# A change to a kernel

A Trainium2 kernel in Tile for eight cores. Each change is traced through the code before it is run; then its result is given, and at the end why.

## The inputs

From the reference program:

~~~python
kernel_name = 'mk_prb_d1_jaxref_r4_b363d1'
_drawn_inputs = setup_float32
def setup_float32(seed: int=0):
    np.random.seed(seed)
    _w = jnp.asarray
    def _L0_attn_setup():
        import jax, jax.numpy as jnp
        import numpy as np
        BSZ, L, D, N = (2, 512, 256, 16)
        key = jax.random.key(0)
        ks = jax.random.split(key, 6)
        x = jax.random.normal(ks[0], (BSZ, L, D), dtype=jnp.float32)
        A = -0.5 - 0.5 * jax.random.uniform(ks[1], (D, N), dtype=jnp.float32)
        s = 1.0 / np.sqrt(D)
        W_delta = jax.random.normal(ks[2], (D, D), dtype=jnp.float32) * s
        delta_bias = jnp.zeros((D,), dtype=jnp.float32)
        W_B = jax.random.normal(ks[3], (D * N, D), dtype=jnp.float32) * s
        W_C = jax.random.normal(ks[4], (D * N, D), dtype=jnp.float32) * s
        return {'x': x, 'A': A, 'W_delta': W_delta, 'delta_bias': delta_bias, 'W_B': W_B, 'W_C': W_C}
    _L0_attn_in = _L0_attn_setup()
    def _L0_ffn_setup():
        import jax, jax.numpy as jnp
        import numpy as np
        E = 8
        K = 2
        D = 256
        P = 1024
        key = jax.random.key(0)
        ks = jax.random.split(key, 8)
        s = lambda fan_in: 1.0 / np.sqrt(fan_in)
        x = jax.random.normal(ks[0], (2, 512, D), dtype=jnp.float32)
        W1 = jax.random.normal(ks[1], (E, D, P), dtype=jnp.float32) * s(D)
        b1 = jax.random.normal(ks[2], (E, P), dtype=jnp.float32) * 0.01
        W2 = jax.random.normal(ks[3], (E, P, D), dtype=jnp.float32) * s(P)
        b2 = jax.random.normal(ks[4], (E, D), dtype=jnp.float32) * 0.01
        Wr = jax.random.normal(ks[5], (D, E), dtype=jnp.float32) * s(D)
        br = jax.random.normal(ks[6], (E,), dtype=jnp.float32) * 0.01
        return {'x': x, 'W1': W1, 'b1': b1, 'W2': W2, 'b2': b2, 'Wr': Wr, 'br': br}
    _L0_ffn_in = _L0_ffn_setup()
    _d = {'L0_attn_x': _L0_attn_in['x'], 'L0_attn_A': _L0_attn_in['A'], 'L0_attn_W_delta': _L0_attn_in['W_delta'], 'L0_attn_delta_bias': _L0_attn_in['delta_bias'], 'L0_attn_W_B': _L0_attn_in['W_B'], 'L0_attn_W_C': _L0_attn_in['W_C'], 'L0_ffn_W1': _L0_ffn_in['W1'], 'L0_ffn_b1': _L0_ffn_in['b1'], 'L0_ffn_W2': _L0_ffn_in['W2'], 'L0_ffn_b2': _L0_ffn_in['b2'], 'L0_ffn_Wr': _L0_ffn_in['Wr'], 'L0_ffn_br': _L0_ffn_in['br']}
    _x0 = _d['L0_attn_x']
    _d['L0_attn_x'] = jax.random.normal(jax.random.fold_in(jax.random.key(0), 1), (2, 2048, 256), dtype=_x0.dtype)
    del _x0
    return _d
def setup_float32(seed=0):
    import zlib
    import numpy as np
    out = dict(_drawn_inputs(seed))
    spreads = {'L0_attn_delta_bias': (0.0, 0.1)}
    factors = {'L0_ffn_b1': 38.052, 'L0_ffn_b2': 25.632, 'L0_ffn_br': 5.714}
    for name, (base, spread) in spreads.items():
        noise = np.random.default_rng([zlib.crc32(name.encode()), seed]).standard_normal(out[name].shape)
        drawn = base * np.exp(spread * noise) if base else spread * noise
        out[name] = jnp.asarray(drawn.astype(out[name].dtype))
    for name, factor in factors.items():
        out[name] = (out[name] * factor).astype(out[name].dtype)
    return out
def setup_inputs():
    return {k: jnp.asarray(v).astype(jnp.bfloat16) for k, v in setup_float32(0).items()}
~~~

## The kernel

This version passes the check below.

~~~python
import contextlib
import numpy as np
import ml_dtypes
from concourse import mybir, bass
BF = mybir.dt.bfloat16
F32 = mybir.dt.float32
I32 = mybir.dt.int32
U32 = mybir.dt.uint32
AF = mybir.ActivationFunctionType
ALU = mybir.AluOpType
AX = mybir.AxisListType
ET = mybir.EngineType
P = 128
NCH = 4
CH = 512
NJ = 8
E = 8
CAP = 192
PB = 1
EPS = 1e-5
GROUPS = [list(range(8))]
def input_shard_spec():
    q = ("core_b", "hbm")
    return {
        "L0_attn_x": ("core_a", None, None),
        "L0_attn_A": (q, None),
        "L0_attn_W_delta": (q, None),
        "L0_attn_delta_bias": (q,),
        "L0_attn_W_B": (q, None),
        "L0_attn_W_C": (q, None),
    }
def kernel(tc, ins, outs):
    nc = tc.nc
    x, A_d = ins["L0_attn_x"], ins["L0_attn_A"]
    Wd_d, db_d = ins["L0_attn_W_delta"], ins["L0_attn_delta_bias"]
    WB_d, WC_d = ins["L0_attn_W_B"], ins["L0_attn_W_C"]
    W1_d, b1_d, W2_d, b2_d = (ins["L0_ffn_" + k] for k in ("W1", "b1", "W2", "b2"))
    Wr_d, br_d = ins["L0_ffn_Wr"], ins["L0_ffn_br"]
    out = outs[0]
    nc.scalar.preload_act_table_set("natural_log_exp_and_others")
    q = nc.sync.partition_id() % 4
    ppid = nc.gpsimd.partition_id()
    pq, pb = ppid % 4, ppid // 4
    ident_d = nc.inline_tensor(np.eye(256, dtype=ml_dtypes.bfloat16), name="ident_c")
    cn = np.zeros((P, 3 * P + CAP), dtype=np.float32)
    cn[:, 0:P] = np.eye(P)
    cn[:, P:2 * P] = -np.eye(P)
    cn[:, 2 * P:3 * P] = np.triu(np.ones((P, P)), 1)
    cn[:, 3 * P:] = np.arange(CAP)[None, :]
    cn_d = nc.inline_tensor(cn.astype(ml_dtypes.bfloat16), name="cn_c")
    e1 = np.zeros((P, E, CAP), dtype=np.float32)
    for e in range(E):
        e1[e, e, :] = 1.0
    e1_d = nc.inline_tensor(e1.reshape(P, E * CAP).astype(ml_dtypes.bfloat16), name="e1_c")
    ybuf = nc.dram_tensor("ybuf", [E * CAP, 256], BF, kind="Internal")
    xbuf = nc.dram_tensor("xbuf", [E * CAP, 256], BF, kind="Internal")
    with contextlib.ExitStack() as st:
        cst = st.enter_context(tc.sbuf_pool(name="cst", bufs=1))
        wk = st.enter_context(tc.sbuf_pool(name="wk", bufs=2))
        ps = st.enter_context(tc.psum_pool(name="ps", bufs=1))
        def ptile(shape, dt, tag="m", bufs=3):
            return ps.tile(shape, dt, tag=tag, bufs=bufs, name=tag)
        xs = [cst.tile([P, 4, 256], BF, name=f"x{c}") for c in range(NCH)]
        def load_x(c, eng):
            eng.dma_start(out=xs[c][:], in_=x[0, c * CH:(c + 1) * CH, :].rearrange("(t p) d -> p t d", p=P))
        load_x(0, nc.sync)
        xo = cst.tile([P, 4, 256], BF, name="xo")
        nc.sync.dma_start(out=xo[:], in_=x[0, bass.ds(q * CH, CH), :].rearrange("(t p) d -> p t d", p=P))
        eps = cst.tile([P, 1], F32, name="eps")
        nc.vector.memset(eps[:], EPS)
        ones = cst.tile([P, CH], BF, name="ones")
        nc.vector.memset(ones[:], 1.0)
        dbr = cst.tile([P, P], BF, name="dbr")
        nc.vector.memset(dbr[:], 0.0)
        con = cst.tile([P, 3 * P + CAP], BF, name="con")
        nc.scalar.dma_start(out=con[:], in_=cn_d[:, :])
        ident, nident, triu, iota = (con[:, 0:P], con[:, P:2 * P], con[:, 2 * P:3 * P], con[:, 3 * P:])
        wdr = cst.tile([64, 256], BF, name="wdr")
        nc.scalar.dma_start(out=wdr[:], in_=Wd_d[:, :])
        wBr = wk.tile([P, NJ, 256], BF, tag="r4", bufs=2, name="wBr")
        wCr = wk.tile([P, NJ, 256], BF, tag="r4", bufs=2, name="wCr")
        Ab = cst.tile([P, NJ], BF, name="Ab")
        sel2 = cst.tile([P, 64], BF, name="sel2")
        selh = cst.tile([P, 2, 64], BF, name="selh")
        half = [slice(0, 64), slice(64, 128)]
        for nh in range(2):
            nc.gpsimd.dma_start(out=Ab[half[nh], :], in_=A_d[:, nh * 8:nh * 8 + 8])
        for nh in range(2):
            nc.gpsimd.dma_start(out=dbr[0:1, half[nh]], in_=db_d[:].rearrange("(a b) -> a b", a=1))
        wr = cst.tile([P, 2, 8], BF, name="wr")
        nc.gpsimd.dma_start(out=wr[:], in_=Wr_d[:, :].rearrange("(t p) e -> p t e", p=P))
        brb = cst.tile([P, 8], BF, name="brb")
        nc.gpsimd.dma_start(out=brb[:], in_=br_d[:].rearrange("(a e) -> a e", a=1).to_broadcast([P, 8]))
        for wt, wd in ((wBr, WB_d), (wCr, WC_d)):
            for nh in range(2):
                nc.sync.dma_start(out=wt[half[nh], :, :], in_=wd[:, :].rearrange("(d h j) k -> h d j k", h=2, j=NJ)[nh])
        nc.gpsimd.dma_start(out=selh[:], in_=ident_d[:, :].rearrange("(t p) c -> p t c", p=P)[:, :, bass.ds(pq * 64, 64)])
        load_x(1, nc.sync)
        load_x(2, nc.sync)
        load_x(3, nc.sync)
        for nh in range(2):
            nc.gpsimd.dma_start(out=sel2[half[nh], :], in_=ident_d[0:64, 0:64])
        b2t = cst.tile([8, 256], BF, name="b2t")
        nc.gpsimd.dma_start(out=b2t[:], in_=b2_d[:, :])
        b1t = cst.tile([P, 1024], BF, name="b1t")
        nc.gpsimd.memset(b1t[:], 0.0)
        nc.gpsimd.dma_start(out=b1t[0:E, :], in_=b1_d[:, :])
        b1b = cst.tile([64, P], BF, name="b1b")
        nc.sync.dma_start(out=b1b[:], in_=b1_d[:, :].rearrange("e (c p) -> (e c) p", p=P))
        b1T = cst.tile([P, 64], F32, name="b1T")
        e1t = cst.tile([P, 2, CAP], BF, name="e1t")
        nc.sync.dma_start(out=e1t[:].rearrange("a b c -> a (b c)"), in_=e1_d[:, 0:2 * CAP])
        WBUF = 3
        def load_w(e):
            w = wk.tile([P, 4096], BF, tag="w12", bufs=WBUF, name="w12")
            w1 = w[:, 0:2048].rearrange("p (t f) -> p t f", t=2)
            w2 = w[:, 2048:4096].rearrange("p (t f) -> p t f", t=8)
            nc.sync.dma_start(out=w1, in_=W1_d[e].rearrange("(t p) f -> p t f", p=P))
            nc.sync.dma_start(out=w2, in_=W2_d[e].rearrange("(t p) f -> p t f", p=P))
            return w1, w2
        g = cst.tile([P, 2, 4, 256], BF, name="g")
        nc.gpsimd.memset(g[:], 0.0)
        nc.sync.dma_start(out=xbuf[0:1024, :].rearrange("(p f) d -> p f d", p=P), in_=g[:].rearrange("p a b d -> p (a b) d"))
        nc.sync.dma_start(out=xbuf[1024:1536, :].rearrange("(p f) d -> p f d", p=P), in_=g[:, 0])
        NS = mybir.DependencyInfo(mybir.DependencyClass.NoSync, mybir.DependencyReason.DATA)
        cur, prev = [], []
        TABLED = (AF.Exp, AF.Ln, AF.Gelu_apprx_tanh)
        def chain(r):
            if cur:
                tc.add_manual_dep(r.ins, cur[0].ins.name, NS, reason="act tables")
            else:
                for a in prev:
                    tc.add_manual_dep(r.ins, a.ins.name, NS, reason="act tables")
            cur.append(r)
        def next_table():
            prev[:] = cur
            cur.clear()
        def act(o, i, f, **kw):
            r = nc.scalar.activation(o, i, f, **kw)
            if f in TABLED:
                chain(r)
            return r
        def act_copy(o, i):
            return nc.scalar.activation(o, i, AF.Copy)
        def dve_copy(o, i):
            return nc.vector.tensor_copy(o, i)
        mvs, rss = {}, {}
        def st(xt, tag):
            st6 = wk.tile([P, 4, 6], F32, tag="st6", name="st6")
            mvs[tag] = cst.tile([P, 4, 2], F32, name=f"mv{tag}")
            rss[tag] = cst.tile([P, 4], F32, name=f"rs{tag}")
            for tb in range(4):
                nc.vector.bn_stats(out=st6[:, tb, :], in_=xt[:, tb, :])
            for tb in range(4):
                nc.vector.bn_aggr(out=mvs[tag][:, tb, :], in_=st6[:, tb, :])
        def rstd(tag):
            act(rss[tag][:], mvs[tag][:, :, 1], AF.Ln, bias=eps[:, 0:1])
            act(rss[tag][:], rss[tag][:], AF.Exp, scale=-0.5)
        def nm(xt, xn, tag):
            mv, rs = mvs[tag], rss[tag]
            for tb in range(4):
                nc.vector.tensor_scalar(xn[:, tb, :], xt[:, tb, :], mv[:, tb, 0:1], rs[:, tb:tb + 1],
                                  op0=ALU.subtract, op1=ALU.mult)
        def transpose_chunk(xn, dst, copy):
            for kt in range(2):
                pt = ptile([P, CH], BF)
                for tb in range(4):
                    nc.tensor.transpose(pt[:, tb * P:(tb + 1) * P], xn[:, tb, kt * P:(kt + 1) * P], ident)
                copy(dst[:, kt, :], pt[:])
        xnT = [cst.tile([P, 2, CH], BF, name=f"xnT{c}") for c in range(NCH)]
        xd = [cst.tile([P, CH], BF, name=f"xd{c}") for c in range(NCH)]
        dl = [cst.tile([P, CH], F32, name=f"dl{c}") for c in range(NCH)]
        Af = cst.tile([P, NJ], F32, name="Af")
        rA = cst.tile([P, NJ], F32, name="rA")
        wdT = cst.tile([P, 2, P], BF, name="wdT")
        wBT = cst.tile([P, 2, NJ, P], BF, name="wBT")
        wCT = cst.tile([P, 2, NJ, P], BF, name="wCT")
        sel = cst.tile([P, 2, P], BF, name="sel")
        for nh in range(2):
            nc.gpsimd.tensor_copy(sel[:, :, nh * 64:nh * 64 + 64], selh[:])
        xno = cst.tile([P, 4, 256], BF, name="xno")
        xoT = wk.tile([P, 2, CH], BF, tag="oT", bufs=1, name="xoT")
        rw = cst.tile([P, 4, 8], F32, name="rw")
        acc = cst.tile([P, 4, 256], F32, name="acc")
        mo = cst.tile([P, 4, 256], BF, name="mo")
        wts = cst.tile([P, 2, 4], F32, name="wts")
        posf = cst.tile([P, 4, 8], F32, name="posf")
        maskf = cst.tile([P, 4, 8], F32, name="maskf")
        idx = cst.tile([P, 2, 4], U32, name="idx")
        fl = cst.tile([1, 1], I32, name="fl")
        def wd_prep():
            pt = ptile([P, 2, 64], BF)
            for kt in range(2):
                nc.tensor.transpose(pt[:, kt, :], wdr[:, kt * P:(kt + 1) * P], ident[0:64, 0:64])
            for nh in range(2):
                act_copy(wdT[:, :, nh * 64:nh * 64 + 64], pt[:])
        def b1_prep():
            pt = ptile([P, 64], BF)
            nc.tensor.transpose(pt[:], b1b[:], ident[0:64, 0:64])
            dve_copy(b1T[:], pt[:])
        def a_prep():
            nc.vector.tensor_copy(Af[:], Ab[:])
            nc.vector.reciprocal(rA[:], Af[:])
        def w_scale():
            for j in range(NJ):
                nc.vector.tensor_scalar(wBr[:, j, :], wBr[:, j, :], rA[:, j:j + 1], None, op0=ALU.mult)
        def w_prep(gq, which):
            wr_, wT_ = ((wBr, wBT), (wCr, wCT))[which]
            for kt in range(2):
                pt = ptile([P, 4, P], BF)
                for i in range(4):
                    nc.tensor.transpose(pt[:, i, :], wr_[:, gq * 4 + i, kt * P:(kt + 1) * P], ident)
                (act_copy if kt else dve_copy)(wT_[:, kt, gq * 4:gq * 4 + 4, :], pt[:])
        pms = {}
        def tr(c):
            pts = []
            for kt in range(2):
                pt = ptile([P, CH], BF)
                for tb in range(4):
                    nc.tensor.transpose(pt[:, tb * P:(tb + 1) * P], xs[c][:, tb, kt * P:(kt + 1) * P], ident)
                pts.append(pt)
            pms[c] = pts
        def tr_ev(c):
            for kt in range(2):
                act_copy(xnT[c][:, kt, :], pms[c][kt][:])
        def dmm(c):
            pm = ptile([P, CH], F32)
            for kt in range(2):
                nc.tensor.matmul(pm[:], wdT[:, kt, :], xnT[c][:, kt, :], start=kt == 0, stop=False)
            nc.tensor.matmul(pm[:], dbr[:], ones[:], start=False, stop=True)
            px = ptile([P, CH], F32)
            for kt in range(2):
                nc.tensor.matmul(px[:], sel[:, kt, :], xnT[c][:, kt, :], start=kt == 0, stop=kt == 1)
            pms[c] = (pm, px)
        zcs = {}
        def sp(c):
            pm, px = pms[c]
            zc = wk.tile([P, CH], F32, tag="zc", bufs=1, name="zc")
            act(zc[:], pm[:], AF.Abs)
            act(zc[:], zc[:], AF.Exp, scale=-1.0)
            act(zc[:], zc[:], AF.Ln, bias=1.0)
            act_copy(xd[c][:], px[:])
            zcs[c] = zc
        def dlt(c):
            nc.vector.scalar_tensor_tensor(dl[c][:], pms[c][0][:], 0.0, zcs[c][:], op0=ALU.max, op1=ALU.add)
        Abar = {}
        def expo(c, js):
            for j in js:
                t = wk.tile([P, CH], F32, tag="Abar", bufs=19, name="Abar")
                act(t[:], dl[c][:], AF.Exp, scale=Af[:, j:j + 1])
                Abar[c, j] = t[:]
        tiles = [(c, j) for c in range(NCH) for j in range(NJ)]
        NT = len(tiles)
        pBC, BCs, ws, us, hfs, vs, ys, hprev = {}, {}, {}, {}, {}, {}, {}, {}
        def t_bc(i):
            if not 0 <= i < NT:
                return
            c, j = tiles[i]
            pBC[i] = ptile([P, 2, CH], F32, "BC", 2)
            for k, wT in enumerate((wBT, wCT)):
                for kt in range(2):
                    nc.tensor.matmul(pBC[i][:, k, :], wT[:, kt, j, :], xnT[c][:, kt, :], start=kt == 0, stop=kt == 1)
        def t_ev(i):
            if not 0 <= i < NT:
                return
            BCs[i] = wk.tile([P, 2, CH], BF, tag="BC", bufs=4, name="BC")
            act_copy(BCs[i][:], pBC.pop(i)[:])
            ws[i] = wk.tile([P, CH], BF, tag="w", bufs=4, name="w")
            nc.gpsimd.tensor_tensor(ws[i][:], BCs[i][:, 0, :], xd[tiles[i][0]][:], op=ALU.mult)
        def t_u(i):
            if not 0 <= i < NT:
                return
            us[i] = wk.tile([P, CH], F32, tag="u", bufs=2, name="u")
            nc.vector.scalar_tensor_tensor(us[i][:], Abar[tiles[i]], 1.0, ws.pop(i)[:], op0=ALU.subtract, op1=ALU.mult)
        def t_scan(i):
            if not 0 <= i < NT:
                return
            c, j = tiles[i]
            init = 0.0 if c == 0 else hprev[j][:, 0:1]
            hf = wk.tile([P, CH], BF, tag="hf", bufs=3, name="hf")
            nc.vector.tensor_tensor_scan(hf[:], Abar[c, j], us.pop(i)[:], init, op0=ALU.mult, op1=ALU.add)
            if c < NCH - 1:
                hl = wk.tile([P, 1], BF, tag=f"hl{j}", bufs=2, name="hl")
                nc.gpsimd.tensor_copy(hl[:], hf[:, CH - 1:CH])
                hprev[j] = hl
            hfs[i] = hf
        def t_v(i):
            if not 0 <= i < NT:
                return
            vs[i] = wk.tile([P, CH], BF, tag="v", bufs=3, name="v")
            nc.vector.tensor_tensor(vs[i][:], hfs.pop(i)[:], BCs.pop(i)[:, 1, :], op=ALU.mult)
        def t_ys(i):
            if not 0 <= i < NT:
                return
            c, j = tiles[i]
            if j == 0:
                ys[c] = ptile([P, 4, 64], F32, "ys", 1)
            v = vs.pop(i)
            for tb in range(4):
                nc.tensor.matmul(ys[c][:, tb, :], v[:, tb * P:(tb + 1) * P], sel2[:],
                                 start=(j == 0 and tb == 0), stop=(j == NJ - 1 and tb == 3), skip_group_check=True)
        def bc(ap, ax, shape):
            return ap.unsqueeze(ax).to_broadcast(shape)
        S3 = [P, 4, 8]
        def router():
            V = nc.vector
            mvo, rso = mvs["o"], rss["o"]
            pcs = ptile([P, 8], F32)
            for kt in range(2):
                nc.tensor.matmul(pcs[:], ones[:, 0:P], wr[:, kt, :], start=kt == 0, stop=kt == 1)
            cs = cst.tile([P, 8], F32, name="cs")
            V.tensor_copy(cs[:], pcs[:])
            psc = ptile(S3, F32)
            for tb in range(4):
                for kt in range(2):
                    nc.tensor.matmul(psc[:, tb, :], xoT[:, kt, tb * P:(tb + 1) * P], wr[:, kt, :],
                                     start=kt == 0, stop=kt == 1)
            yield
            sc = cst.tile(S3, F32, name="sc")
            V.tensor_tensor(sc[:], bc(cs[:], 1, S3), bc(mvo[:, :, 0], 2, S3), op=ALU.mult)
            V.tensor_tensor(sc[:], psc[:], sc[:], op=ALU.subtract)
            V.tensor_tensor(sc[:], sc[:], bc(rso[:], 2, S3), op=ALU.mult)
            V.tensor_tensor(sc[:], sc[:], bc(brb[:], 1, S3), op=ALU.add)
            m8 = cst.tile(S3, F32, name="m8")
            i8 = cst.tile(S3, U32, name="i8")
            for tb in range(4):
                V.max(out=m8[:, tb, :], in_=sc[:, tb, :])
                V.max_index(out=i8[:, tb, :], in_max=m8[:, tb, :], in_values=sc[:, tb, :])
            dd = cst.tile([P, 4], F32, name="dd")
            V.tensor_tensor(dd[:], m8[:, :, 1], m8[:, :, 0], op=ALU.subtract)
            yield
            act(dd[:], dd[:], AF.Exp)
            i2 = cst.tile([P, 4, 2], F32, name="i2")
            V.tensor_copy(i2[:], i8[:, :, 0:2])
            oh = cst.tile([P, 2, 4, 8], F32, name="oh")
            for k in range(2):
                V.tensor_tensor(oh[:, k], bc(iota[:, 0:8], 1, S3), bc(i2[:, :, k], 2, S3), op=ALU.is_equal)
            V.tensor_tensor(maskf[:], oh[:, 0], oh[:, 1], op=ALU.add)
            mb = cst.tile(S3, BF, name="mb")
            V.tensor_copy(mb[:], maskf[:])
            pp = ptile([P, 5, 8], F32)
            for tb in range(4):
                for t2 in range(tb):
                    nc.tensor.matmul(pp[:, tb, :], ones[:, 0:P], mb[:, t2, :], start=t2 == 0, stop=False)
                nc.tensor.matmul(pp[:, tb, :], triu, mb[:, tb, :], start=tb == 0, stop=True)
            for tb in range(4):
                nc.tensor.matmul(pp[:, 4, :], ones[:, 0:P], mb[:, tb, :], start=tb == 0, stop=tb == 3)
            V.tensor_scalar(wts[:, 0, :], dd[:], 1.0, None, op0=ALU.add)
            V.reciprocal(wts[:, 0, :], wts[:, 0, :])
            V.tensor_tensor(wts[:, 1, :], wts[:, 0, :], dd[:], op=ALU.mult)
            yield
            V.tensor_copy(posf[:], pp[:, 0:4, :])
            e192 = cst.tile([P, 8], F32, name="e192")
            V.tensor_scalar(e192[:], iota[:, 0:8], float(CAP), None, op0=ALU.mult)
            sl = cst.tile(S3, F32, name="sl")
            V.tensor_scalar(sl[:], posf[:], CAP - 0.5, 4096.0, op0=ALU.is_gt, op1=ALU.mult)
            V.tensor_tensor(sl[:], sl[:], posf[:], op=ALU.add)
            V.tensor_tensor(sl[:], sl[:], bc(e192[:], 1, S3), op=ALU.add)
            rk = cst.tile([P, 2, 4, 8], F32, name="rk")
            sf = cst.tile([P, 2, 4], F32, name="sf")
            for k in range(2):
                V.tensor_tensor(rk[:, k], oh[:, k], sl[:], op=ALU.mult)
            V.tensor_reduce(out=sf[:], in_=rk[:], axis=AX.X, op=ALU.add)
            V.tensor_copy(idx[:], sf[:])
            yield
            fm = cst.tile([1, 1], F32, name="fm")
            V.tensor_reduce(out=fm[:], in_=pp[0:1, 4, :], axis=AX.X, op=ALU.max)
            V.tensor_copy(fl[:], fm[:])
            for k in range(2):
                V.tensor_tensor(rk[:, k], oh[:, k], bc(wts[:, k, :], 2, S3), op=ALU.mult)
            V.tensor_tensor(rw[:], rk[:, 0], rk[:, 1], op=ALU.add)
            rwb = cst.tile(S3, BF, name="rwb")
            V.tensor_copy(rwb[:], rw[:])
            prT = ptile([8, CH], BF)
            for tb in range(4):
                nc.tensor.transpose(prT[:, tb * P:(tb + 1) * P], rwb[:, tb, :], ident)
            yield
            rT = cst.tile([8, CH], BF, name="rT")
            V.tensor_copy(rT[:], prT[:])
            pys = []
            for hp in range(2):
                py = ptile([P, 2, 256], F32)
                for t2 in range(2):
                    tb = hp * 2 + t2
                    nc.tensor.matmul(py[:, t2, :], rT[:, tb * P:(tb + 1) * P], b2t[:], start=True, stop=True)
                pys.append(py)
            yield
            for hp in range(2):
                V.tensor_tensor(acc[:, hp * 2:hp * 2 + 2, :], pys[hp][:], xo[:, hp * 2:hp * 2 + 2, :], op=ALU.add)
        xeT = {}
        hT = {}
        wts_e = {}
        xg = {}
        sc_first = []
        def dispatch(tbs):
            for tb in tbs:
                for k in range(2):
                    r = nc.gpsimd.indirect_dma_start(xbuf[:, :], bass.IndirectOffsetOnAxis(idx[:, k, tb:tb + 1], 0),
                                                     xno[:, tb, :], None, bounds_check=E * CAP - 1, oob_is_err=False)
                    for f in sc_first:
                        tc.declare_no_dep(r.ins, f.ins, reason="rows of two scatters are distinct")
                    sc_first.append(r)
        def fetch():
            xv = xbuf[:, :].rearrange("(e s) d -> s e d", s=CAP)
            xg["m"] = cst.tile([P, 8, 256], BF, name="xgm")
            xg["z"] = cst.tile([P, 4, 256], BF, name="xgz")
            nc.sync.dma_start(out=xg["m"][:], in_=xv[0:P])
            for h in range(2):
                nc.sync.dma_start(out=xg["z"][h * 64:h * 64 + 64], in_=xv[P:CAP, h::2, :])
        pgs, phs, pas = {}, {}, {}
        def g_pe(pr):
            pgs[pr] = []
            for kt in range(2):
                pg = ptile([P, 2, CAP], BF)
                ks = slice(kt * P, kt * P + P)
                for h in range(2):
                    nc.tensor.transpose(pg[:, h, 0:P], xg["m"][:, 2 * pr + h, ks], ident)
                nc.tensor.transpose(pg[:, :, P:CAP], xg["z"][:, pr, ks], ident)
                pgs[pr].append(pg)
        def g_ev(pr):
            t = wk.tile([P, 2, 2 * CAP], BF, tag="xeT", bufs=2, name="xeT")
            for kt in range(2):
                dve_copy(t[:, kt, :], pgs[pr][kt][:].rearrange("p a b -> p (a b)"))
            xeT[pr] = t
            hT[pr] = wk.tile([P, 2, 8, CAP], BF, tag="hT", bufs=2, name="hT")
            for e in (2 * pr, 2 * pr + 1):
                wts_e[e] = load_w(e)
        def u_pe(e, f2):
            pr, h = e // 2, e % 2
            w1 = wts_e[e][0]
            ph = ptile([P, 2, CAP], F32)
            for i in range(2):
                f = f2 * 2 + i
                if pr < PB:
                    nc.tensor.matmul(ph[:, i, :], b1t[:, f * P:(f + 1) * P], e1t[:, e, :], start=True, stop=False)
                for kt in range(2):
                    nc.tensor.matmul(ph[:, i, :], w1[:, kt, f * P:(f + 1) * P], xeT[pr][:, kt, h * CAP:(h + 1) * CAP],
                                     start=pr >= PB and kt == 0, stop=kt == 1)
            phs[e, f2] = ph
        def u_act(e, f2):
            ph, dst = phs.pop((e, f2)), hT[e // 2]
            if e // 2 < PB:
                act(dst[:, e % 2, f2 * 2:f2 * 2 + 2, :], ph[:], AF.Gelu_apprx_tanh)
            else:
                for i in range(2):
                    f = f2 * 2 + i
                    act(dst[:, e % 2, f, :], ph[:, i, :], AF.Gelu_apprx_tanh, bias=b1T[:, e * 8 + f:e * 8 + f + 1])
        def d_main(pr, h):
            if h == 0:
                pas[pr] = (ptile([P, 2, 256], F32), wk.tile([P, 3, 256], BF, tag="ya", bufs=2, name="ya"))
            w2 = wts_e[2 * pr + h][1]
            for f in range(8):
                nc.tensor.matmul(pas[pr][0][:, h, :], hT[pr][:, h, f, 0:P], w2[:, f, :], start=f == 0, stop=f == 7)
        def d_rest(pr):
            pa, ya = pas[pr]
            act_copy(ya[:, 0:2, :], pa[:])
            pz = ptile([P, 256], F32)
            for h in range(2):
                w2 = wts_e[2 * pr + h][1]
                for f in range(8):
                    nc.tensor.matmul(pz[h * 64:h * 64 + 64, :], hT[pr][:, h, f, P:CAP], w2[:, f, :], start=f == 0, stop=f == 7)
            pas[pr] = (pz, ya)
            nc.sync.dma_start(out=yv[0:P, 2 * pr:2 * pr + 2, :], in_=ya[:, 0:2, :])
        def d_out(pr):
            pz, ya = pas[pr]
            act_copy(ya[:, 2, :], pz[:])
            for h in range(2):
                nc.sync.dma_start(out=yv[P:CAP, 2 * pr + h, :], in_=ya[h * 64:h * 64 + 64, 2, :])
        yv = ybuf[:, :].rearrange("(e s) d -> s e d", s=CAP)
        def combine(tb):
            for k in range(2):
                nc.gpsimd.indirect_dma_start(g[:, k, tb, :], None, ybuf[:, :],
                                             bass.IndirectOffsetOnAxis(idx[:, k, tb:tb + 1], 0),
                                             bounds_check=E * CAP - 1, oob_is_err=False)
            t = wk.tile([P, 256], F32, tag="cmb", name="cmb")
            nc.vector.scalar_tensor_tensor(t[:], g[:, 0, tb, :], wts[:, 0, tb:tb + 1], acc[:, tb, :],
                                           op0=ALU.mult, op1=ALU.add)
            nc.vector.scalar_tensor_tensor(mo[:, tb, :], g[:, 1, tb, :], wts[:, 1, tb:tb + 1], t[:],
                                           op0=ALU.mult, op1=ALU.add)
        def dense_if_overflow():
            flag = nc.values_load(fl[:], engines=[ET.PE, ET.Activation, ET.DVE, ET.SP], min_val=0, max_val=512)
            with tc.If(flag > CAP):
                nc.vector.tensor_scalar(wts[:], wts[:], 0.0, None, op0=ALU.mult)
                oT = wk.tile([P, 2, CH], BF, tag="oT", bufs=1, name="oT")
                transpose_chunk(xno, oT, dve_copy)
                for e in range(E):
                    w1, w2 = load_w(e)
                    for hf in range(2):
                        hd = wk.tile([P, 8, 256], BF, tag="hT", bufs=2, name="hd")
                        for f in range(8):
                            ph = ptile([P, 256], F32)
                            for kt in range(2):
                                nc.tensor.matmul(ph[:], w1[:, kt, f * P:(f + 1) * P], oT[:, kt, hf * 256:hf * 256 + 256],
                                                 start=kt == 0, stop=kt == 1)
                            nc.scalar.activation(hd[:, f, :], ph[:], AF.Gelu_apprx_tanh, bias=b1T[:, e * 8 + f:e * 8 + f + 1])
                        for t2 in range(2):
                            tb = hf * 2 + t2
                            py = ptile([P, 256], F32)
                            for f in range(8):
                                nc.tensor.matmul(py[:], hd[:, f, t2 * P:(t2 + 1) * P], w2[:, f, :], start=f == 0, stop=f == 7)
                            nc.vector.scalar_tensor_tensor(acc[:, tb, :], py[:], rw[:, tb, e:e + 1], acc[:, tb, :],
                                                           op0=ALU.mult, op1=ALU.add)
        mx = cst.tile([P, 4, 64], BF, name="mx")
        EV = cst.tile([P, NCH - 1, 4, 8, 64], BF, name="EV")
        ev3 = wk.tile([P, 4, 8, 64], BF, tag="r4", bufs=2, name="ev3")
        NL = NCH - 1
        def gather(dst, src, pat):
            with tc.collective(replica_groups=GROUPS, shared_outs=[dst], sems=1) as cc:
                (recv,) = cc.sems
                inc = cc.remote_dma_broadcast_einops(dst, src, remote_sem=recv, repeat=pat)
                cc.wait_inc(recv, inc, acquire=[dst])
        def gather_y(c):
            yo = wk.tile([P, 4, 64], BF, tag="yo", name="yo")
            act_copy(yo[:], ys[c][:])
            gather(EV[:, c], yo[:], "R p t f -> S p t R f")
        def exchange_moe(tb):
            Mall = wk.tile([P, 8, 256], BF, tag="w12", bufs=WBUF, name="Mall")
            gather(Mall[:], mo[:, tb, :], "R p f -> S p R f")
            mv_ = Mall[:].rearrange("p (b c) (q d) -> p b c q d", b=2, q=4)
            nc.gpsimd.tensor_copy(mx[:, tb, :], mv_[:, bass.ds(pb, 1), NL, bass.ds(pq, 1), :])
            ev = EV[:, :, tb].rearrange("p c (b q) d -> p c b (q d)", b=2)
            nc.vector.tensor_tensor(ev, ev, Mall[:].rearrange("p (b c) d -> p c b d", b=2)[:, 0:NL], op=ALU.add)
            for b in range(2):
                nc.sync.dma_start(out=out[b, 0:NL * CH, :].rearrange("(c t p) d -> t p c d", p=P, t=4)[tb], in_=ev[:, :, b, :])
        def finish_last():
            yo = wk.tile([P, 4, 64], BF, tag="yo", name="yo")
            nc.vector.tensor_tensor(yo[:], ys[NL][:], mx[:], op=ALU.add)
            gather(ev3[:], yo[:], "R p t f -> S p t R f")
            for b in range(2):
                nc.sync.dma_start(
                    out=out[b, NL * CH:, :].rearrange("(t p) (q d) -> p t q d", p=P, q=4),
                    in_=ev3[:, :, 4 * b:4 * b + 4, :])
        R = router()
        def up_steps(pr):
            r = []
            last = None
            for e in (2 * pr, 2 * pr + 1):
                for f2 in range(4):
                    def step(e=e, f2=f2, last=last):
                        u_pe(e, f2)
                        if last:
                            u_act(*last)
                    r.append(step)
                    last = (e, f2)
            r.append(lambda last=last: u_act(*last))
            return r
        def down_steps(pr):
            return [lambda: d_main(pr, 0), lambda: d_main(pr, 1), lambda: d_rest(pr), lambda: d_out(pr)]
        def startup():
            st(xs[0], 0)
            rstd(0)
            wd_prep()
            a_prep()
            transpose_chunk(xo, xoT, act_copy)
            nm(xs[0], xs[0], 0)
            tr(0)
            st(xo, "o")
            tr_ev(0)
            dmm(0)
            next(R, None)
            rstd("o")
            w_scale()
            sp(0)
            next(R, None)
            w_prep(0, 0)
            dlt(0)
            nm(xo, xno, "o")
            w_prep(0, 1)
            next(R, None)
            t_bc(0)
            expo(0, (0, 1))
            next(R, None)
            t_ev(0)
            t_bc(1)
            t_ev(1)
            t_u(0)
            next(R, None)
            dispatch((0,))
            expo(0, (2, 3))
            t_bc(2)
            w_prep(1, 0)
            w_prep(1, 1)
            expo(0, (4, 5, 6, 7))
        A = {
            0: [b1_prep, lambda: dispatch((1,)), lambda: st(xs[1], 1), lambda: rstd(1), lambda: next(R, None)],
            1: [lambda: dispatch((2,)), lambda: nm(xs[1], xs[1], 1), lambda: tr(1), lambda: next(R, None)],
            2: [lambda: dispatch((3,)), fetch, lambda: tr_ev(1), lambda: dmm(1), lambda: st(xs[2], 2), lambda: rstd(2)],
            3: [lambda: sp(1), lambda: dlt(1), lambda: next(R, None)],
            4: [lambda: expo(1, (0, 1)), lambda: st(xs[3], 3), lambda: rstd(3), lambda: nm(xs[2], xs[2], 2)],
            5: [lambda: expo(1, (2, 3, 4)), lambda: tr(2), lambda: tr_ev(2)],
            6: [lambda: dmm(2), lambda: expo(1, (5, 6, 7)), lambda: sp(2), lambda: dlt(2)],
            7: [lambda: g_pe(0), lambda: g_ev(0)],
        }
        up0 = up_steps(0)
        A[8] = [next_table] + up0[0:3] + [lambda: nm(xs[3], xs[3], 3)]
        A[9] = up0[3:6]
        A[10] = up0[6:9] + [lambda: tr(3), lambda: tr_ev(3)]
        dn0 = down_steps(0)
        A[11] = [next_table, lambda: chain(nc.scalar.preload_act_table_set("natural_log_exp_and_others")),
                 lambda: dmm(3), lambda: expo(2, (0, 1)), dn0[0], lambda: sp(3), lambda: dlt(3)]
        A[12] = [lambda: expo(2, (2, 3, 4, 5)), dn0[1]]
        A[13] = [lambda: expo(2, (6, 7)), dn0[2], lambda: expo(3, (0, 1)), dn0[3]]
        A[14] = [lambda: expo(3, (2, 3, 4)), lambda: g_pe(1), lambda: g_ev(1)]
        A[15] = [lambda: expo(3, (5, 6, 7))]
        steps = []
        for pr in (1, 2, 3):
            u = up_steps(pr)
            if pr == 1:
                steps.append(next_table)
            steps += u
            if pr < 3:
                steps += [lambda pr=pr: g_pe(pr + 1), lambda pr=pr: g_ev(pr + 1)]
            steps += down_steps(pr)
        S0, S1 = 16, 25
        for k, f in enumerate(steps):
            A.setdefault(S0 + k * (S1 - S0) // len(steps), []).append(f)
        A.setdefault(S1, []).append(dense_if_overflow)
        for tb in range(4):
            A.setdefault(S1 + 1 + tb, []).append(lambda tb=tb: (combine(tb), exchange_moe(tb)))
        with contextlib.nullcontext():
            startup()
            for i in range(NT + 2):
                if i >= NJ + 1 and i % NJ == 1 and i < NT:
                    gather_y(i // NJ - 1)
                if i >= 1:
                    t_bc(i + 2)
                todo = A.get(i, [])
                for f in todo[:len(todo) // 2]:
                    f()
                t_ev(i + 2)
                t_scan(i)
                t_u(i + 1)
                t_v(i)
                for f in todo[len(todo) // 2:]:
                    f()
                t_ys(i - 1)
            finish_last()
~~~

## The check

Each version is built for the chip and then run in the instruction-level simulator with its race detector on. The run must end, and the outputs must be finite and agree with the reference within bounds. A version can fail by a data race, a semaphore race, a deadlock, NaN or inf, wrong values, a read of memory that it has not written, or a refusal by the build. The simulator fills memory that was never written with NaN and refuses most reads of bytes that still belong to an earlier tile. Tile gives a tile its slot at its first write; tiles of one tag take their slots in the order in which the code first writes them, while other ready work may be reordered; a deadlock over slots is found when the kernel is built.

## Change 1, to the kernel above

~~~diff
--- before.py
+++ after.py
@@ -611,7 +611,7 @@
             if pr < 3:
                 steps += [lambda pr=pr: g_pe(pr + 1), lambda pr=pr: g_ev(pr + 1)]
             steps += down_steps(pr)
-        S0, S1 = 16, 25
+        S0, S1 = 16, 22
         for k, f in enumerate(steps):
             A.setdefault(S0 + k * (S1 - S0) // len(steps), []).append(f)
         A.setdefault(S1, []).append(dense_if_overflow)
~~~

### Trace

1. The diff has one hunk: `S0, S1 = 16, 25` becomes `16, 22`. It alters the slot index of every entry of `steps`, the slot of `dense_if_overflow` (25 to 22), and the slots of `combine(tb), exchange_moe(tb)` (26..29 to 23..26). Buffers reached through these include `w12`, `hT`, `xeT`, `ya`, PSUM tag `m`, `ybuf`, `acc`, `wts`, `g`, `mo`, `mx`, `EV`. No shape, tag or buffer count is altered.

2. Distribution of `steps`. `up_steps` gives 9 entries (8 steps and a trailing `u_act`) and `down_steps` gives 4. Pair 1: 1 + 9 + 2 + 4 = 16. Pair 2: 15. Pair 3: 13. The total is 44. Slots are `16 + k*6//44`: k=0 gives 16, k=22 gives 19, k=43 gives 16 + 258//44 = 21. All land before slot 22, in list order. The last `d_out(3)` at 21 precedes `combine(0)` at 23, so every `ybuf` row is written in code before the indirect reads.

3. Do the denser slots upset table order or tiles? The `next_table` of pair 1 is still at k=0, slot 16, and the last Exp group is `A[15]`'s `expo(3, (5, 6, 7))`. Exps therefore still all precede the Gelus. Each `load_w` comes from `g_ev`, whose position relative to its `u_pe` uses is unchanged. In tag `m`, each step still allocates and drains in the same list order: `last` keeps two `ph` tiles, and `d_main` keeps `pa` until `d_rest` copies it. Between these come no new `m` tiles, because `t_bc` uses tag `BC` and `t_ys` uses tag `ys`. No slot cycle appears.

4. Does `dense_if_overflow` at 22 see its operands? `fl`, `rw`, `acc` and `wts` come from the router, whose `next(R, None)` calls end at slot 3. The router has seven segments divided by six yields; startup calls it five times, and slots 0, 1 and 3 supply three more, so it is exhausted. `b1T` is written at slot 0. This closes.

5. Exchange slots against `gather_y`. The gather line is `if i >= NJ + 1 and i % NJ == 1 and i < NT: gather_y(i // NJ - 1)`. With NJ = 8 and NT = 32 it fires at i=9 (c=0), i=17 (c=1) and i=25 (c=2). Each writes `EV[:, c]` by `gather(EV[:, c], yo[:], ...)`. No other line writes `EV` before `exchange_moe`: there is no memset.

6. Which parts of `EV` does `exchange_moe` read? `ev = EV[:, :, tb].rearrange(...)` covers all NCH-1 = 3 chunks, and `nc.vector.tensor_tensor(ev, ev, Mall..., op=ALU.add)` reads them in place. Before the change, tb=0 ran at slot 26, after i=25, so all three were in place. Now tb=0 runs at i=23 and tb=1 at i=24.

7. Trip by hand, i=23: `todo` has one entry and `len(todo)//2` is 0, so it runs after `t_v(23)`. At that point `EV[:, 0]` and `EV[:, 1]` have been gathered, while `EV[:, 2]` has not. Even `ys[2]` is unfinished, since `t_ys(23)` (c=2, j=7) runs at the end of i=24. The add reads `EV[:, 2, 0]`, which is 8*64 = 512 bf16 per partition, with no writer. At i=24 the same holds for `EV[:, 2, 1]`. At i=25 the gather precedes tb=2, and tb=3 at 26 is also served.

8. Could reordering repair it? Dependencies follow code order: the read comes first and the gather becomes a write after it. The later `gather_y(2)` is held behind the add and the output DMA, so the scheduler cannot supply the data. `EV` is a `cst` tile with bufs=1 and its own name, first written by `gather_y(0)`, so nothing earlier lent it finite values. The bytes of chunk 2 are memory never written, filled with NaN.

9. What follows: the sum for chunk 2 goes by `out[b, 0:NL * CH, :]` into rows 1024..1535 for tb=0 and 1, in both batches, and is not stored again. If the read itself were let through, NaN would stand in the output.

10. Remaining places: `mx[:, tb, :]` is still written for all tb by slot 26, before `finish_last`. The gather order is the same in every core's program, so no peer waits differently.

11. Weighing: the single fault is certain on every schedule. The vector add at slot 23 reads `EV[:, 2, 0]` before `gather_y(2)` at 25. The forecast is a failure at that read of unwritten memory; NaN as the reported symptom is the close alternative.

Verdict before the run: it reads memory that it has not written, or goes out of bounds (chance of passing: 3 in 100).

### Result

The version read memory that it had not written, or went out of bounds.

~~~text
concourse.bass_interp.WorkerFailure: Worker process crashed during simulation: 1 (exit code 1), 2 (exit code 1), 4 (exit code 1), 5 (exit code 1), 6 (exit code 1), 7 (exit code 1)
Worker 1 raised RuntimeError: Attempt to read data for sbuf tensor EV_193 (id: 58) accessed memory that's partially uninitialized
(The other workers' errors are in this exception's `raised`, and on stderr.)
~~~

## Trying a fix

Steps 6 and 7 of the trace found this fault. The partially uninitialized tensor `EV_193` is `EV`: `exchange_moe` for tb 0 and 1 runs at slots 23 and 24, while chunk 2 is first written at 25. Only the exchanges must wait; `combine` may stay early.

~~~diff
--- before.py
+++ after.py
@@ -617,5 +617,6 @@
         A.setdefault(S1, []).append(dense_if_overflow)
         for tb in range(4):
-            A.setdefault(S1 + 1 + tb, []).append(lambda tb=tb: (combine(tb), exchange_moe(tb)))
+            A.setdefault(S1 + 1 + tb, []).append(lambda tb=tb: combine(tb))
+            A.setdefault(max(S1 + 1 + tb, NJ * NL + 1), []).append(lambda tb=tb: exchange_moe(tb))
         with contextlib.nullcontext():
             startup()
~~~

The bound `NJ * NL + 1` is 25, so the exchanges of tb 0, 1 and 2 run at slot 25, after that slot's `gather_y(2)`, and tb 3 at 26. Each `mo[:, tb, :]` is written by its `combine` first. The order of the collectives is that of the passing kernel, and `Mall` still has three slots. Remaining risk: three exchanges now stand close together, and the overflow branch precedes `gather_y(2)`. Neither adds a visible cycle. Chance of passing: 90 in 100.

The patched version passed the check.

The pass confirms that the patched order satisfies the check; the patched version was not run on a chip. The patch cures the fault and keeps slot 22 for `dense_if_overflow` and slots 23 to 26 for `combine`. "Only the exchanges must wait" is too wide: only their add on chunk 2 and its store must. The patch gives up early slots for two whole exchanges. Another place is `exchange_moe`, split so that chunk 2 is added later.

## Why change 1 failed

Dependencies follow code order, so a read of a slice has to stand after its producer in the code. Before the change S1=25 gave this: the first exchange stood one slot after the last `gather_y`.

The fault would also give wrong output on a chip: the add takes whatever bytes stand in chunk 2 for tb=0 and 1, and the sum goes to `out`. Not run on a chip.

The trace in hindsight. Steps 5 to 8 decided it, and they hold.

Step 1: "every entry of `steps`" is too wide. Entries k=0 to 4 stay at slot 16 and k=8 and 9 stay at slot 17; the other 37 move earlier.

Step 9: "rows 1024..1535 for tb=0 and 1" is false: those two blocks are rows 1024..1279; 1280..1535 belong to tb=2 and 3, which read gathered data.

Step 3: "Exps therefore still all precede the Gelus" is false as worded: the Gelus of pair 0 stand in slots 8 to 10, before the Exps of slots 11 to 15. It holds for the Gelus of pairs 1 to 3. "Each `load_w` comes from `g_ev`" leaves out the calls in `dense_if_overflow`.

The result settles the symptom left open in step 11: the read was refused. The patched version passed with `dense_if_overflow` still at 22 and `combine` still at 23 to 26, so these moves of the change were not at fault.

To carry over. When a schedule constant moves a consumer to an earlier loop slot, list every slice that it reads and compare its slot with the slot of each slice's last producer, including the order of the two inside one loop trip.
